# Packing the second layer's eight value groups into one PSUM bank: padded value layout, accumulated value matmuls, and a single evacuate, transpose and normalise path

A Trainium2 kernel in raw Bass, reviewed for correctness before it was run.

## The reference

~~~python
import numpy as np
import jax
import jax.numpy as jnp
def _softmax(x, axis=-1):
    return jax.nn.softmax(x, axis=axis)
def _gelu(x):
    return jax.nn.gelu(x, approximate=True)
def _silu(x):
    return jax.nn.silu(x)
def _sigmoid(x):
    return jax.nn.sigmoid(x)
def _layernorm(x, axis=-1, eps=1e-05):
    m = jnp.mean(x, axis=axis, keepdims=True)
    v = jnp.var(x, axis=axis, keepdims=True)
    return (x - m) / jnp.sqrt(v + eps)
def _scatter_add(tgt, idx, src, axis=0):
    return tgt.at[idx].add(src)
def _segment_sum(src, seg, n):
    return jax.ops.segment_sum(src, seg, n)
kernel_name = 'mk_flamingo_gated_d2_seqx_r8_9cfdcd'
def setup_inputs(seed: int=0):
    np.random.seed(seed)
    _w = jnp.asarray
    def _rec_inputs():
        import jax
        import jax.numpy as jnp
        _rk = jax.random.key(seed)
        x = 7.22e-05 + 1 * jax.random.normal(jax.random.fold_in(_rk, 1), (16, 128, 256), jnp.float32)
        _lenS = 128 - jax.random.randint(jax.random.fold_in(_rk, 7), (16,), 0, max(1, 128 // 4) + 1, jnp.int32)
        _lenS2 = 128 - jax.random.randint(jax.random.fold_in(_rk, 8), (16,), 0, max(1, 128 // 4) + 1, jnp.int32)
        _ctx_512P = jax.random.normal(jax.random.fold_in(_rk, 11), (16, 16, 64), jnp.float32)
        _ctx_512c = jax.random.dirichlet(jax.random.fold_in(_rk, 511), 0.3 * jnp.ones((16,), jnp.float32), (16, 128))
        _ctx_512t = jnp.einsum('bsk,bkd->bsd', _ctx_512c, _ctx_512P)
        _ctx_512t = _ctx_512t * jax.lax.rsqrt(jnp.mean(jnp.square(_ctx_512t)) + 1e-12) * 0.953939
        ctx_512 = -0.000514642 + 1.00011 * (_ctx_512t + 0.3 * jax.random.normal(jax.random.fold_in(_rk, 611), (16, 128, 64), jnp.float32))
        _g = jax.random.normal(jax.random.fold_in(_rk, 9001), (2, 2), jnp.float32)
        _g = jnp.sign(_g) * jnp.maximum(jnp.abs(_g), 1.0) + (_g == 0) * 1.0
        g_xattn = _g[0]
        g_ffn = _g[1]
        return (x, ctx_512, g_xattn, g_ffn)
    x, ctx_512, g_xattn, g_ffn = _rec_inputs()
    def _L0_xattn_setup():
        import jax, jax.numpy as jnp
        import numpy as np
        import math
        D_MODEL = 256
        N_HEADS = 16
        N_GROUPS = 4
        HEADS_PER_GROUP = N_HEADS // N_GROUPS
        HEAD_DIM = D_MODEL // N_HEADS
        B, S = (2, 256)
        key = jax.random.key(seed)
        k1, k2, k3, k4, k5 = jax.random.split(key, 5)
        q = jax.random.normal(k1, (B, S, D_MODEL), dtype=jnp.float32)
        k = jax.random.normal(k2, (B, S, N_GROUPS * HEAD_DIM), dtype=jnp.float32)
        v = jax.random.normal(k3, (B, S, N_GROUPS * HEAD_DIM), dtype=jnp.float32)
        lim = 1.0 / math.sqrt(D_MODEL)
        Wc = jax.random.uniform(k4, (D_MODEL, D_MODEL), minval=-lim, maxval=lim, dtype=jnp.float32)
        bc = jax.random.uniform(k5, (D_MODEL,), minval=-lim, maxval=lim, dtype=jnp.float32)
        return {'q': q, 'k': k, 'v': v, 'Wc': Wc, 'bc': bc}
    _L0_xattn_all = _L0_xattn_setup()
    _L0_xattn_in = {k: v for k, v in _L0_xattn_all.items() if k in ('Wc', 'bc')}
    del _L0_xattn_all
    def _L0_ffn_setup():
        import jax, jax.numpy as jnp
        import numpy as np
        def _sparsify_2to4(h):
            B, S, I = h.shape
            g = h.reshape(B, S, I // 4, 4)
            a = jnp.abs(g)
            _, idx = jax.lax.top_k(a, 2)
            pos = jnp.arange(4)
            mask = (pos == idx[..., 0:1]) | (pos == idx[..., 1:2])
            return (g * mask.astype(g.dtype)).reshape(B, S, I)
        key = jax.random.key(seed)
        k1, k2, k3, k4 = jax.random.split(key, 4)
        B, S, H, I = (4, 256, 256, 1024)
        x = jax.random.normal(k1, (B, S, H), dtype=jnp.float32)
        w_gate = jax.random.normal(k2, (H, I), dtype=jnp.float32) / np.sqrt(H)
        w_up = jax.random.normal(k3, (H, I), dtype=jnp.float32) / np.sqrt(H)
        w_down = jax.random.normal(k4, (I, H), dtype=jnp.float32) / np.sqrt(I)
        return {'x': x, 'w_gate': w_gate, 'w_up': w_up, 'w_down': w_down}
    _L0_ffn_all = _L0_ffn_setup()
    _L0_ffn_in = {k: v for k, v in _L0_ffn_all.items() if k in ('w_gate', 'w_up', 'w_down')}
    del _L0_ffn_all
    def _L1_xattn_setup():
        import jax, jax.numpy as jnp
        import numpy as np
        import math
        NUM_Q_HEADS = 32
        NUM_KV_HEADS = 8
        key = jax.random.key(seed)
        k1, k2, k3 = jax.random.split(key, 3)
        B, S, E = (2, 256, 256)
        kv_E = NUM_KV_HEADS * (E // NUM_Q_HEADS)
        q = jax.random.normal(k1, (B, S, E), dtype=jnp.float32)
        k = jax.random.normal(k2, (B, S, kv_E), dtype=jnp.float32)
        v = jax.random.normal(k3, (B, S, kv_E), dtype=jnp.float32)
        return {'q': q, 'k': k, 'v': v}
    _L1_xattn_all = _L1_xattn_setup()
    _L1_xattn_in = {k: v for k, v in _L1_xattn_all.items() if k in ()}
    del _L1_xattn_all
    def _L1_ffn_setup():
        import jax, jax.numpy as jnp
        import numpy as np
        B, S, DIM = (2, 256, 256)
        INTER = 176
        E = 8
        K = 2
        SHARED = 1
        ROUTE_SCALE = 1.0
        def _expert(xt, w1, w2, w3, cw=None):
            h = jax.nn.silu((xt @ w1.T).astype(jnp.float32)) * (xt @ w3.T).astype(jnp.float32)
            if cw is not None:
                h = cw[:, None] * h
            return h.astype(xt.dtype) @ w2.T
        key = jax.random.key(seed)
        ks = jax.random.split(key, 9)
        bf = lambda k, shape: (jax.random.normal(k, shape, dtype=jnp.float32) * 0.02).astype(jnp.bfloat16)
        return {'x': jax.random.normal(ks[0], (B, S, DIM), dtype=jnp.float32).astype(jnp.bfloat16), 'gate_w': jax.random.normal(ks[1], (E, DIM), dtype=jnp.float32) * 0.02, 'gate_b': jax.random.normal(ks[2], (E,), dtype=jnp.float32) * 0.01, 'w1': bf(ks[3], (E, INTER, DIM)), 'w2': bf(ks[4], (E, DIM, INTER)), 'w3': bf(ks[5], (E, INTER, DIM)), 'sw1': bf(ks[6], (SHARED * INTER, DIM)), 'sw2': bf(ks[7], (DIM, SHARED * INTER)), 'sw3': bf(ks[8], (SHARED * INTER, DIM))}
    _L1_ffn_all = _L1_ffn_setup()
    _L1_ffn_in = {k: v for k, v in _L1_ffn_all.items() if k in ('gate_w', 'gate_b', 'w1', 'w2', 'w3', 'sw1', 'sw2', 'sw3')}
    del _L1_ffn_all
    return {'x': x, 'ctx_512': ctx_512, 'g_xattn': g_xattn, 'g_ffn': g_ffn, 'L0_xattn_Wc': _L0_xattn_in['Wc'], 'L0_xattn_bc': _L0_xattn_in['bc'], 'L0_ffn_w_gate': _L0_ffn_in['w_gate'], 'L0_ffn_w_up': _L0_ffn_in['w_up'], 'L0_ffn_w_down': _L0_ffn_in['w_down'], 'L1_ffn_gate_w': _L1_ffn_in['gate_w'], 'L1_ffn_gate_b': _L1_ffn_in['gate_b'], 'L1_ffn_w1': _L1_ffn_in['w1'], 'L1_ffn_w2': _L1_ffn_in['w2'], 'L1_ffn_w3': _L1_ffn_in['w3'], 'L1_ffn_sw1': _L1_ffn_in['sw1'], 'L1_ffn_sw2': _L1_ffn_in['sw2'], 'L1_ffn_sw3': _L1_ffn_in['sw3']}
def reference(x, ctx_512, g_xattn, g_ffn, L0_xattn_Wc, L0_xattn_bc, L0_ffn_w_gate, L0_ffn_w_up, L0_ffn_w_down, L1_ffn_gate_w, L1_ffn_gate_b, L1_ffn_w1, L1_ffn_w2, L1_ffn_w3, L1_ffn_sw1, L1_ffn_sw2, L1_ffn_sw3):
    import jax
    import jax.numpy as jnp
    def _L0_xattn_ref(q, k, v, Wc, bc):
        import jax, jax.numpy as jnp
        import numpy as np
        import math
        D_MODEL = 256
        N_HEADS = 16
        N_GROUPS = 4
        HEADS_PER_GROUP = N_HEADS // N_GROUPS
        HEAD_DIM = D_MODEL // N_HEADS
        B, S = (2, 256)
        b, s, _ = q.shape
        qh = q.reshape(b, s, N_GROUPS, HEADS_PER_GROUP, HEAD_DIM).transpose(0, 2, 3, 1, 4)
        kh = k.reshape(b, s, N_GROUPS, HEAD_DIM).transpose(0, 2, 1, 3)
        vh = v.reshape(b, s, N_GROUPS, HEAD_DIM).transpose(0, 2, 1, 3)
        scale = 1.0 / math.sqrt(HEAD_DIM)
        scores = jnp.einsum('bghsd,bgtd->bghst', qh, kh) * scale
        probs = jax.nn.softmax(scores, axis=-1)
        out = jnp.einsum('bghst,bgtd->bghsd', probs, vh)
        out = out.transpose(0, 3, 1, 2, 4).reshape(b, s, D_MODEL)
        return out @ Wc.T + bc
    def _L0_ffn_ref(x, w_gate, w_up, w_down):
        import jax, jax.numpy as jnp
        import numpy as np
        def _sparsify_2to4(h):
            B, S, I = h.shape
            g = h.reshape(B, S, I // 4, 4)
            a = jnp.abs(g)
            _, idx = jax.lax.top_k(a, 2)
            pos = jnp.arange(4)
            mask = (pos == idx[..., 0:1]) | (pos == idx[..., 1:2])
            return (g * mask.astype(g.dtype)).reshape(B, S, I)
        h = jax.nn.silu(jnp.einsum('bsh,hi->bsi', x, w_gate)) * jnp.einsum('bsh,hi->bsi', x, w_up)
        h_sparse = _sparsify_2to4(h)
        return jnp.einsum('bsi,ih->bsh', h_sparse, w_down)
    def _L1_xattn_ref(q, k, v):
        import jax, jax.numpy as jnp
        import numpy as np
        import math
        NUM_Q_HEADS = 32
        NUM_KV_HEADS = 8
        B, S, E = q.shape
        H, KV = (NUM_Q_HEADS, NUM_KV_HEADS)
        D = E // H
        G = H // KV
        scale = math.sqrt(D)
        qh = q.reshape(B, S, KV, G, D).transpose(0, 2, 3, 1, 4)
        kh = k.reshape(B, S, KV, D).transpose(0, 2, 1, 3)
        vh = v.reshape(B, S, KV, D).transpose(0, 2, 1, 3)
        scores = jnp.einsum('bkgsd,bktd->bkgst', qh, kh) / scale
        weights = jax.nn.softmax(scores, axis=-1)
        out = jnp.einsum('bkgst,bktd->bkgsd', weights, vh)
        return out.transpose(0, 3, 1, 2, 4).reshape(B, S, E)
    def _L1_ffn_ref(x, gate_w, gate_b, w1, w2, w3, sw1, sw2, sw3):
        import jax, jax.numpy as jnp
        import numpy as np
        B, S, DIM = (2, 256, 256)
        INTER = 176
        E = 8
        K = 2
        SHARED = 1
        ROUTE_SCALE = 1.0
        def _expert(xt, w1, w2, w3, cw=None):
            h = jax.nn.silu((xt @ w1.T).astype(jnp.float32)) * (xt @ w3.T).astype(jnp.float32)
            if cw is not None:
                h = cw[:, None] * h
            return h.astype(xt.dtype) @ w2.T
        Bx, Sx, D = x.shape
        xt = x.reshape(-1, D)
        T = xt.shape[0]
        scores = xt.astype(jnp.float32) @ gate_w.T
        scores = jnp.sqrt(jax.nn.softplus(scores))
        biased = scores + gate_b
        _, idx = jax.lax.top_k(biased, K)
        weights = jnp.take_along_axis(scores, idx, axis=1) * ROUTE_SCALE
        cw = jnp.einsum('tk,tke->te', weights, jax.nn.one_hot(idx, E, dtype=jnp.float32))
        y = jnp.zeros((T, D), dtype=xt.dtype)
        for e in range(E):
            y = y + _expert(xt, w1[e], w2[e], w3[e], cw[:, e])
        z = _expert(xt, sw1, sw2, sw3)
        return (y + z).reshape(Bx, Sx, D)
    x = x + jnp.tanh(g_xattn[0]) * _L0_xattn_ref(_layernorm(x, axis=-1), ctx_512, ctx_512, L0_xattn_Wc, L0_xattn_bc)
    x = x + jnp.tanh(g_ffn[0]) * _L0_ffn_ref(_layernorm(x, axis=-1), L0_ffn_w_gate, L0_ffn_w_up, L0_ffn_w_down)
    x = x + jnp.tanh(g_xattn[1]) * _L1_xattn_ref(_layernorm(x, axis=-1), ctx_512, ctx_512)
    x = x + jnp.tanh(g_ffn[1]) * _L1_ffn_ref(_layernorm(x, axis=-1), L1_ffn_gate_w, L1_ffn_gate_b, L1_ffn_w1, L1_ffn_w2, L1_ffn_w3, L1_ffn_sw1, L1_ffn_sw2, L1_ffn_sw3)
    return x
_drawn_inputs = setup_inputs
def setup_inputs(seed=0):
    import zlib
    import numpy as np
    out = dict(_drawn_inputs(seed))
    spreads = {'g_ffn': (-1.0, 0.6)}
    factors = {'L1_ffn_gate_w': 4.297,
     'L1_ffn_gate_b': 8.0,
     'L1_ffn_w1': 3.741,
     'L1_ffn_w2': 3.654,
     'L1_ffn_w3': 3.664,
     'L1_ffn_sw1': 5.124,
     'L1_ffn_sw2': 5.081,
     'L1_ffn_sw3': 5.065}
    for name, (base, spread) in spreads.items():
        noise = np.random.default_rng([zlib.crc32(name.encode()), seed]).standard_normal(out[name].shape)
        drawn = base * np.exp(spread * noise) if base else spread * noise
        out[name] = jnp.asarray(drawn.astype(out[name].dtype))
    for name, factor in factors.items():
        out[name] = (out[name] * factor).astype(out[name].dtype)
    return out
~~~

## The kernel before

This version passed the check below.

Parts that the change does not touch are left out, as marked.

~~~python
from contextlib import ExitStack
import numpy as np
import concourse.bass as bass
from concourse import mybir
ALU = mybir.AluOpType
ACT = mybir.ActivationFunctionType
F32 = mybir.dt.float32
F32R = mybir.dt.float32r
BF16 = mybir.dt.bfloat16
AX = mybir.AxisListType
def flamingo_block(nc, x, ctx_kv, ctx_t, g_x, g_f, wc_t, bc, w_up, w_down, gate_w_t, gate_b, w13, w2, out):
    B, T, D = x.shape
    C = ctx_kv.shape[2]
    P = 128
    assert T == P and D == 2 * P and C == 64
    KT = D // P
    G0, HD0 = 4, 16
    G1, HD1 = 8, 8
    HPG = 4
    BLK = 32
    I0 = w_down.shape[0]
    E = gate_b.shape[0]
    EI = 176
    I1 = (E + 1) * EI
    NT1 = -(-I1 // P)
    PAIR = 2 * EI
    EPS = 1e-5
    NS = 4
    RND = B // NS
    assert I0 == 8 * P and E == 8
    ctx = ExitStack()
    with ctx:
        def sb(name, shape, dt=F32):
            return ctx.enter_context(nc.sbuf_tensor(name, shape, dt))
        def sem(name):
            return ctx.enter_context(nc.semaphore(name))
# ... lines 37 to 52 left out
        neg_half = sb("neg_half", [P, 1])
        half = sb("half", [P, E])
        tie = sb("tie", [P, 2, E, E], BF16)
        xr = [sb(f"xr_{s}", [P, D]) for s in range(NS)]
        v1 = [sb(f"v1_{s}", [P, G1, BLK]) for s in range(NS)]
        x0 = [sb(f"x0_{b}", [P, D]) for b in range(2)]
        y = sb("y", [P, D])
        ct = [sb(f"ct_{b}", [P, C]) for b in range(2)]
        v0 = [sb(f"v0_{b}", [P, G0, BLK]) for b in range(2)]
        k0a = [sb(f"k0a_{s}", [P, G0, T], F32R) for s in range(2)]
        k0b = [sb(f"k0b_{s}", [P, G0, T], F32R) for s in range(2)]
        k1 = [sb(f"k1_{s}", [P, G1, T], F32R) for s in range(2)]
        a_stat = sb("a_stat", [P, 6])
        a_mv = sb("a_mv", [P, 2])
        a_ve = sb("a_ve", [P, 1])
        a_rs = sb("a_rs", [P, 1])
        a_xn = sb("a_xn", [P, D])
        q0a = sb("q0a", [P, HPG, G0, BLK])
        q0b = sb("q0b", [P, HPG, G0, BLK])
        q1 = sb("q1", [P, HPG, G1, BLK])
        qt = [sb(f"qt{b}", [P, 2, HPG * T], F32R) for b in range(2)]
        pt = sb("pt", [P, G1, HPG * T])
        ot = sb("ot", [P, 2, HPG * T])
        rec = sb("rec", [P, HPG, G1])
        on = sb("on", [P, D])
        ao_hi = sb("ao_hi", [P, KT, P], F32R)
        ao_lo = sb("ao_lo", [P, KT, P], F32R)
# ... lines 80 to 86 left out
        HW = NT1 * P
# ... lines 88 to 92 left out
        CH = 512
        NG = CH // 4
# ... lines 95 to 101 left out
        cmp = sb("cmp", [P, 2, E, E], BF16)
        rank = sb("rank", [P, E])
        cw = [sb(f"cw{b}", [P, E]) for b in range(2)]
        half_bank = [[ctx.enter_context(nc.psum_tensor(f"bank{h}{b}", [P, 512], F32)) for b in range(2)]
                     for h in range(4)]
        QK, PV, UP, DOWN = half_bank
        kd0a = nc.dram_tensor("kd0a", (G0, 2, HD0, B * T), F32, kind="Internal").ap()
        kd0b = nc.dram_tensor("kd0b", (G0, HD0, B * T), F32, kind="Internal").ap()
        kd1 = nc.dram_tensor("kd1", (G1, 3, HD1, B * T), F32, kind="Internal").ap()
        names = """
        ld_kt ld_small ld_up ld_down ld_wc ld_w13 ld_w2 scratch_k0 scratch_k1
        c_mem c_sel c_oh c_tg c_hi c_kh c_kl c_lo c_vec
        xb_done v0_done v1_done
        a_stats a_mvd a_veps a_rstd a_norm a_q_hi a_q_hi2 a_q_lo a_qt_ps a_qt_ps2 a_qt a_qt2
        a_m a_r a_mt_ps a_mt_ps2 a_mt a_mt2 a_mclear a_s a_e
        a_pv a_pv2 a_ot a_ot2 a_otT a_otT2 a_rec a_rec2 a_on a_on2 a_onT a_aohi a_aolo a_proj a_out
        f_stats f_mvd f_veps f_rstd f_norm f_xt_ps f_at_hi f_at_lo
        f_g0 f_u0 f_g1 f_u1 f_sg0 f_sg1 f_h0 f_h1
        f_gx1 f_ux1 f_sgx1 f_hx1 f_gx2 f_ux2 f_sgx2 f_hx2 f_gx3 f_ux3 f_sgx3 f_hx3
        f_abs0 f_abs1 f_pairs0 f_pairs1 f_first0 f_first1 f_second0 f_second1 f_cmp0 f_cmp1 f_lead0 f_lead1 f_cmp2 f_cmp3 f_rank f_keep0 f_keep1 f_hm0 f_hm1
        f_sh f_ro f_lg f_sgs f_hs f_r2 f_r3 f_r4 f_r5 f_r6 f_r7 f_r8 f_r9 f_r11 f_cw
        f_t0 f_t1 f_t2 f_t3 f_th0 f_th1 f_th2 f_th3 f_tl0 f_tl1 f_tl2 f_tl3 f_y f_out
        """.split()
        S = {n: sem(n) for n in names}
        ld_x = [sem(f"ld_x{b}") for b in range(2)]
        ld_ct = [sem(f"ld_ct{b}") for b in range(2)]
        ld_k0 = [sem(f"ld_k0{s}") for s in range(2)]
        ld_k1 = [sem(f"ld_k1{s}") for s in range(2)]
        st_y = sem("st_y")
        def wait(eng, name, n):
            eng.wait_ge(S[name], n + 1)
# ... lines 133 to 145 left out
        PLACE = {
# ... lines 147 to 165 left out
        def rounds(eng, halves, weights=None):
            def slot(p, t, first=0):
                now = []
                for h in range(first, 4):
                    q, k = (p, t - h) if t >= h else (p - 1, t - h + 2 * NS)
                    if not (isinstance(q, int) and q < 0):
                        now.append(((h, k // NS), halves[h](q, k % NS, k // NS)))
# ... lines 173 to 193 left out
        G = [G0, G1]
        HD = [HD0, HD1]
        @block.sync
        def _(sp):
# ... lines 198 to 203 left out
            def load_x(i, s):
                sp.dma_start(x0[s][:, :], x[i]).then_inc(ld_x[s], 16)
                sp.dma_start(ct[s][:, :], ctx_kv[i]).then_inc(ld_ct[s], 16)
            def load_k0(i, s):
                for g in range(G0):
# ... lines 209 to 220 left out
            for g in range(G0):
                for a in range(2):
                    sp.dma_start(kd0a[g, a], kh[HD0 * g:HD0 * (g + 1), :].bitcast(F32)).then_inc(S["scratch_k0"], 16)
            sp.wait_ge(S["c_kl"], 1)
            sp.dma_start(kd0b.rearrange("g d n -> (g d) n"), kl.bitcast(F32)).then_inc(S["scratch_k0"], 16)
# ... lines 226 to 230 left out
            for g in range(G1):
                for a in range(3):
                    part = (kh, kh, kl)[a]
                    sp.dma_start(kd1[g, a], part[HD1 * g:HD1 * (g + 1), :].bitcast(F32)).then_inc(S["scratch_k1"], 16)
            sp.wait_ge(S["scratch_k1"], 16 * 3 * G1)
            for s in range(2):
                load_k1(s, s)
            def store(p, s):
                wait(sp, "f_out", 2 * NS * p + NS + s)
                sp.dma_start(out[NS * p + s], y[:, :]).then_inc(st_y, 16)
            def body(p, last=False):
                for s in range(NS):
                    n, i, b = halves_index(p, s, 0)
                    if not (isinstance(p, int) and p == 0):
                        store(p - 1, s)
                    if not (last and s >= 2):
                        wait(sp, "a_norm", n)
                        wait(sp, "xb_done", i)
                        wait(sp, "v0_done", i)
                        wait(sp, "v1_done", i)
                        load_x(i + 2, b)
                    if not (last and s >= 2):
                        wait_part(sp, "a_s", n, 8)
                        load_k0(i + 2, b)
                for s in range(NS):
                    n, i, b = halves_index(p, s, 1)
                    if not (last and s >= 2):
                        wait_part(sp, "a_s", n, 8)
                        load_k1(i + 2, b)
            body(0)
            with sp.Fori(1, RND - 1) as p:
                body(p)
            body(RND - 1, last=True)
            for s in range(NS):
                store(RND - 1, s)
            sp.wait_ge(st_y, 16 * B)
        @block.gpsimd
        def _(pool):
            for t in (q0a, q0b, q1):
                pool.memset(t[:, :, :, :], 0.0).then_inc(S["c_mem"], 1)
            for t in (pt[:, 0:4, :], w2_r[:, NT1 - 1, :].bitcast(F32)):
                pool.memset(t, 0.0).then_inc(S["c_mem"], 1)
            for t in (*v0, *v1):
                pool.memset(t[:, :, :], 0.0).then_inc(S["c_mem"], 1)
            pool.memset(ident[:, :], 0.0).then_inc(S["c_mem"], 1)
            pool.memset(neg_half[:, :], -0.5).then_inc(S["c_mem"], 1)
            pool.memset(half[:, :], 0.5).then_inc(S["c_mem"], 1)
            pool.memset(tie[:, :, :, :], 0.0).then_inc(S["c_mem"], 1)
            pool.wait_ge(S["c_mem"], 15)
            pool.affine_select(out=ident[:, :], in_=ident[:, :], compare_op=ALU.not_equal, fill=1.0,
                               base=0, pattern=[[-1, P]], channel_multiplier=1).then_inc(S["c_sel"], 1)
            for half_, row in ((0, HD0), (2, 3 * HD1)):
                v = pt[:, half_, :].rearrange("p (g t) -> p g t", g=4)
                pool.affine_select(out=v, in_=v, compare_op=ALU.not_equal, fill=1.0, base=-row,
                                   pattern=[[-BLK, 4], [0, T]], channel_multiplier=1).then_inc(S["c_sel"], 1)
            for t, d in (*((t, HD0) for t in v0), *((t, HD1) for t in v1)):
                pool.memset(t[:, :, d:d + 1], 1.0).then_inc(S["c_sel"], 1)
            pool.affine_select(out=tie[:, 0], in_=tie[:, 0], compare_op=ALU.is_ge, fill=1.0,
                               base=0, pattern=[[-1, E], [1, E]], channel_multiplier=0).then_inc(S["c_sel"], 1)
            pool.affine_select(out=tie[:, 1], in_=tie[:, 1], compare_op=ALU.is_ge, fill=1.0,
                               base=0, pattern=[[1, E], [-1, E]], channel_multiplier=0).then_inc(S["c_sel"], 1)
            pool.wait_ge(S["c_vec"], 1)
            def rstd(pre, n, mv, ve, rs):
                wait_alone(pool, pre + "mvd", n)
                pool.tensor_scalar(ve[:, :], mv[:, 1:2], EPS, None, ALU.add).then_inc(S[pre + "veps"], 1)
                wait(pool, pre + "veps", n)
                pool.tensor_tensor(rs[:, :], ve[:, :], neg_half[:, :], ALU.pow).then_inc(S[pre + "rstd"], 1)
            def attention_1(p, s, L):
                yield 0
                n, i, b = halves_index(p, s, L)
                rstd("a_", n, a_mv, a_ve, a_rs)
                yield 1
                wait(pool, "a_q_hi", n)
                d = HD[L]
                q = q0a if L == 0 else q1
                xv = a_xn[:, :].rearrange("p (g j d) -> p j g d", g=G[L], j=HPG)
                pool.tensor_tensor(q[:, :, :, d:2 * d], xv, q[:, :, :, 0:d], ALU.subtract).then_inc(S["a_q_lo"], 1)
                yield 2
                if L == 0:
                    pool.wait_ge(ld_x[b], 16 * use(p, s))
                    wait_before(pool, "f_out", n, NS)
                    pool.tensor_tensor(xr[s][:, :], x0[b][:, :], bcg[:, :], ALU.add).then_inc(S["xb_done"], 1)
                    wait_alone(pool, "a_pv", n, 2 if s >= 2 else 2 + NS)
                    pool.wait_ge(ld_ct[b], 16 * use(p, s))
                    pool.tensor_copy(v0[b][:, :, 0:HD0], ct[b][:, :].rearrange("p (g d) -> p g d", g=G0))\
                        .then_inc(S["v0_done"], 1)
                    wait_alone(pool, "a_pv2", i, NS)
                    pool.tensor_copy(v1[s][:, :, 0:HD1], ct[b][:, :].rearrange("p (g d) -> p g d", g=G1))\
                        .then_inc(S["v1_done"], 1)
            def attention_2(p, s, L):
                yield 1
                n, i, b = halves_index(p, s, L)
                if L == 1:
                    wait_alone(pool, "a_mt_ps2", i)
                    pool.memset(q1[:, :, :, 3 * HD1:3 * HD1 + 1], 0.0).then_inc(S["a_mclear"], 1)
            def losers_and_leads(c, i):
                wait_alone(pool, f"f_first{c}", i)
                pool.tensor_scalar(lose[:, :, :, 1], lose[:, :, :, 0], -1.0, 1.0, ALU.mult, ALU.add)\
                    .then_inc(S[f"f_second{c}"], 1)
                wait(pool, f"f_cmp{c}", i)
                pool.tensor_tensor(lead[:, :, 0], both[:, 0, :], both[:, 1, :], ALU.subtract)
                pool.tensor_tensor(lead[:, :, 1], both[:, 1, :], both[:, 0, :], ALU.subtract)\
                    .then_inc(S[f"f_lead{c}"], 1)
            def drop(c, i, b):
                wait(pool, f"f_keep{c}", i)
                h = hid[b][:, CH * c:CH * (c + 1)]
                pool.tensor_tensor(h, h, keep[:, c, :], ALU.mult).then_inc(S[f"f_hm{c}"], 1)
            def ffn_1(p, s, L):
                yield 0
# ... lines 340 to 346 left out
                if L == 1:
# ... lines 348 to 360 left out
                    wait(pool, "f_r7", i)
                    pool.tensor_tensor(rt[:, 8, :], rt[:, 6, :], half[:, :], ALU.pow).then_inc(S["f_r8"], 1)
                    wait(pool, "f_r8", i)
                    pool.tensor_tensor(rt[:, 9, :], rt[:, 8, :], gb[:, :], ALU.add).then_inc(S["f_r11"], 1)
# ... lines 365 to 381 left out
        def _(act):
            act.dma_start(wc_raw, wc_t.rearrange("(k p) n -> p k n", p=P)).then_inc(S["ld_wc"], 16)
            act.wait_ge(S["ld_kt"], 16)
            act.activation(kh, kt_raw, ACT.Copy).then_inc(S["c_kh"], 1)
            for k in range(KT):
                act.dma_start(up_raw[k], w_up[k * P:(k + 1) * P, :]).then_inc(S["ld_up"], 16)
            act.wait_ge(S["ld_small"], 16 * 5)
            act.activation(tg[:, :], graw[:, :], ACT.Tanh).then_inc(S["c_tg"], 1)
            act.activation(gate_hi[:, :, :], gate_raw[:, :, :], ACT.Copy).then_inc(S["c_hi"], 1)
            act.wait_ge(S["ld_wc"], 16)
            act.activation(wc_hi[:, :, :], wc_raw, ACT.Copy).then_inc(S["c_hi"], 1)
            def round_ffn_0_weights(t):
                if t == 0:
                    act.wait_ge(S["ld_up"], 16 * KT)
                    for k in range(KT):
                        act.activation(up_hi[:, k, :], up_raw[k], ACT.Copy).then_inc(S["c_hi"], 1)
                if t == 2:
                    act.wait_ge(S["scratch_k1"], 16 * 3 * G1)
                    act.wait_ge(S["ld_down"], 16)
                    act.activation(down_hi[:, :, :], down_raw, ACT.Copy).then_inc(S["c_hi"], 1)
            def attention_1(p, s, L):
                yield 1
                n, i, b = halves_index(p, s, L)
                d = HD[L]
                wait(act, "a_norm", n)
                xv = a_xn[:, :].rearrange("p (g j d) -> p j g d", g=G[L], j=HPG)
                wait_before(act, "a_mt_ps", n)
                if L and s:
                    wait(act, "a_mt_ps2", i - 1)
                if L == 0:
                    act.activation(q0a[:, :, :, 0:d].bitcast(F32R), xv, ACT.Copy).then_inc(S["a_q_hi"], 1)
                    act.activation(q0b[:, :, :, 0:d].bitcast(F32R), xv, ACT.Copy).then_inc(S["a_q_hi2"], 1)
                else:
                    act.activation(q1[:, :, :, 0:d].bitcast(F32R), xv, ACT.Copy).then_inc(S["a_q_hi"], 1)
                    act.activation(q1[:, :, :, 2 * d:3 * d].bitcast(F32R), xv, ACT.Copy).then_inc(S["a_q_hi2"], 1)
                yield 2
                wait(act, "a_qt_ps", n)
                act.activation(qt[b][:, 0, :], QK[0][:, :], ACT.Copy).then_inc(S["a_qt"], 1)
                if L == 1:
                    wait(act, "a_qt_ps2", i)
                    act.activation(qt[b][:, 1, :], QK[1][:, :], ACT.Copy).then_inc(S["a_qt2"], 1)
            def attention_2(p, s, L):
                yield 0
# ... lines 425 to 427 left out
                if L == 0:
                    act.activation(qt[b][:, 1, :], PV[0][:, :], ACT.Copy).then_inc(S["a_mt"], 1)
                else:
                    act.activation(qt[b][:, 0, :], PV[0][:, :], ACT.Copy).then_inc(S["a_mt"], 1)
                    wait(act, "a_mt_ps2", i)
                    act.activation(qt[b][:, 1, :], PV[1][:, :], ACT.Copy).then_inc(S["a_mt2"], 1)
                step = 8 // G[L]
                for g in range(G[L]):
                    yield 2 + g * step
                    wait_part(act, "a_s", n, step * (g + 1))
                    act.activation(pt[:, g, :], PV[g % 2][:, :], ACT.Exp, scale=float(HD[L]) ** -0.5)\
                       .then_inc(S["a_e"], step)
                yield 10
                wait(act, "a_pv", n)
                act.activation(ot[:, 0, :], PV[0][:, :], ACT.Copy).then_inc(S["a_ot"], 1)
                if L == 1:
                    wait(act, "a_pv2", i)
                    act.activation(ot[:, 1, :], PV[1][:, :], ACT.Copy).then_inc(S["a_ot2"], 1)
                yield 12
                if L == 0:
                    wait(act, "a_onT", i)
                    act.activation(ao_hi[:, :, :], PV[0][:, 0:D].rearrange("p (k t) -> p k t", k=KT), ACT.Copy)\
                       .then_inc(S["a_aohi"], 1)
            def ffn_1(p, s, L):
                yield 2
                n, i, b = halves_index(p, s, L)
                wait(act, "f_xt_ps", n)
                act.activation(at_hi[b][:, :, :], UP[0][:, 0:D].rearrange("p (k t) -> p k t", k=KT), ACT.Copy)\
                   .then_inc(S["f_at_hi"], 1)
                if L == 0:
                    for c in range(2):
                        yield (5, 11)[c]
                        wait(act, f"f_g{c}", i if c else n)
# ... lines 461 to 483 left out
            def hidden_t(n, t, b, cols):
                wait(act, f"f_t{t}", n)
                act.activation(ht_hi[:, 4 * t:4 * t + cols // P, :],
                               DOWN[b][:, 0:cols].rearrange("p (k t) -> p k t", t=P), ACT.Copy)\
                   .then_inc(S[f"f_th{t}"], 1)
            def ffn_2(p, s, L):
# ... lines 490 to 496 left out
                    hidden_t(i, 3, 1, P)
                    for q in range(1, 4):
                        yield 4 * q
                        wait(act, f"f_gx{q}", i)
                        r = PAIR * (q % 2)
                        act.activation(sg[b][:, r:r + PAIR], DOWN[0][:, 0:PAIR], ACT.Silu)\
                           .then_inc(S[f"f_sgx{q}"], 1)
                    yield 15
                    for t in range(2):
                        hidden_t(n, t, t, 4 * P)
                    yield 18
                    hidden_t(i, 2, 0, 4 * P)
            rounds(act, (attention_1, attention_2, ffn_1, ffn_2), round_ffn_0_weights)
        @block.tensor
        def _(pe):
            pe.wait_ge(S["c_sel"], 11)
            pe.wait_ge(S["c_mem"], 15)
            def product(o, a_hi, a_lo, w_hi, w_lo, first, last, free=False):
                pe.matmul(o, a_hi, w_hi, start=first, stop=False, skip_group_check=free)
                if w_lo is not None:
                    pe.matmul(o, a_hi, w_lo, start=False, stop=False, skip_group_check=free)
                return pe.matmul(o, a_lo, w_hi, start=False, stop=last, skip_group_check=free)
            def turn(o, src, count):
                for k in range(count):
                    last = pe.transpose(o[:, P * k:P * (k + 1)], src(k), ident[:, :])
                return last
            def attention_1(p, s, L):
                yield 2
                n, i, b = halves_index(p, s, L)
                tiles = G[L] // 4
                step = 8 // G[L]
                if L == 1:
# ... lines 529 to 533 left out
                if L == 0:
                    turn(QK[0], lambda j: q0a[:, j].rearrange("p g b -> p (g b)"), HPG).then_inc(S["a_qt_ps"], 1)
                else:
                    wait(pe, "a_q_hi2", n)
                    turn(QK[0], lambda j: q1[:, j, 0:4].rearrange("p g b -> p (g b)"), HPG).then_inc(S["a_qt_ps"], 1)
                    turn(QK[1], lambda j: q1[:, j, 4:8].rearrange("p g b -> p (g b)"), HPG).then_inc(S["a_qt_ps2"], 1)
                k_ = (k0a if L == 0 else k1)[b]
                order = [(j, t) for t in range(tiles) for j in range(HPG)]
                for m, (j, t) in enumerate(order):
                    yield 3 + m * step
# ... lines 544 to 550 left out
                    pe.matmul(QK[(1 + m) % 2][:, :], qt[b][:, t, P * j:P * (j + 1)],
                              k_[:, 4 * t:4 * t + 4, :].rearrange("p g t -> p (g t)"), start=True, stop=True)\
                      .then_inc(S["a_m"], step)
            def attention_2(p, s, L):
                yield 0
                n, i, b = halves_index(p, s, L)
                tiles = G[L] // 4
                step = 8 // G[L]
                wait_before(pe, "a_out", n)
                wait_part(pe, "a_r", n, 8)
                if L == 0:
                    wait(pe, "a_q_hi2", n)
                    turn(PV[0], lambda j: q0b[:, j].rearrange("p g b -> p (g b)"), HPG).then_inc(S["a_mt_ps"], 1)
                else:
                    turn(PV[0], lambda j: q1[:, j, 0:4].rearrange("p g b -> p (g b)"), HPG).then_inc(S["a_mt_ps"], 1)
                    turn(PV[1], lambda j: q1[:, j, 4:8].rearrange("p g b -> p (g b)"), HPG).then_inc(S["a_mt_ps2"], 1)
                for g in range(G[L]):
                    yield 2 + g * step
# ... lines 569 to 572 left out
                    if g >= 2:
                        wait_part(pe, "a_e", n, step * (g - 1))
                    o = PV[g % 2][:, :]
                    if L == 0:
                        pe.matmul(o, k0a[b][:, g, :], qt[b][:, 0, :], start=True, stop=False)
                        last = pe.matmul(o, k0b[b][:, g, :], qt[b][:, 1, :], start=False, stop=True)
                    else:
                        last = pe.matmul(o, k1[b][:, g, :], qt[b][:, g // 4, :], start=True, stop=True)
                    last.then_inc(S["a_s"], step)
                yield 10
                wait(pe, "v0_done" if L == 0 else "v1_done", i)
                vv = v0[b] if L == 0 else v1[s]
                wait_part(pe, "a_e", n, 8)
                for t in range(tiles):
                    for g in range(4):
                        last = pe.matmul(PV[t][BLK * g:BLK * (g + 1), :], vv[:, 4 * t + g, :], pt[:, 4 * t + g, :],
                                         start=True, stop=True)
                    last.then_inc(S["a_pv" if t == 0 else "a_pv2"], 1)
                yield 11
                wait(pe, "a_ot", n)
                turn(PV[1] if L == 0 else PV[0], lambda j: ot[:, 0, P * j:P * (j + 1)], HPG).then_inc(S["a_otT"], 1)
                if L == 1:
                    wait(pe, "a_ot2", i)
                    turn(PV[1], lambda j: ot[:, 1, P * j:P * (j + 1)], HPG).then_inc(S["a_otT2"], 1)
                else:
                    yield 12
                    wait(pe, "a_on", n)
                    turn(PV[0], lambda k: on[:, P * k:P * (k + 1)], KT).then_inc(S["a_onT"], 1)
                    yield 13
                    wait(pe, "a_aohi", i)
                    wait(pe, "a_aolo", i)
                    if isinstance(p, int) and p == 0 and s == 0:
                        pe.wait_ge(S["c_hi"], 2)
                        pe.wait_ge(S["c_lo"], 2)
                    for k in range(KT):
                        last = product(PV[1][:, 0:D], ao_hi[:, k, :], ao_lo[:, k, :], wc_hi[:, k, :], wc_lo[:, k, :],
                                       k == 0, k == KT - 1)
                    last.then_inc(S["a_proj"], 1)
            def gate_or_up(o, b, q, off, name):
                for k in range(KT):
                    w = w13_r[:, k, 2 * PAIR * q + off:2 * PAIR * q + off + PAIR]
                    last = product(o[:, 0:PAIR], at_hi[b][:, k, :], at_lo[b][:, k, :], w, None, k == 0, k == KT - 1)
                last.then_inc(S[name + ("0" if q == 0 else f"x{q}")], 1)
            def ffn_1(p, s, L):
                yield 1
# ... lines 618 to 624 left out
                if s if L == 0 else not s:
                    wait(pe, "f_h1", i - 1 if L == 0 else NS * p + NS - 1)
                else:
                    wait_before(pe, "f_h0", n)
                wait(pe, "f_norm", n)
                turn(UP[0], lambda k: f_xn[:, P * k:P * (k + 1)], KT).then_inc(S["f_xt_ps"], 1)
                yield 3
                wait(pe, "f_at_hi", n)
                wait(pe, "f_at_lo", n)
                if L == 0:
                    for c in range(2):
                        yield (3, 7)[c]
                        for b_, off, name in ((0, 0, "f_g"), (1, I0, "f_u")):
# ... lines 638 to 641 left out
                            for k in range(KT):
                                w = slice(off + CH * c, off + CH * (c + 1))
                                last = product(UP[b_][:, :], at_hi[b][:, k, :], at_lo[b][:, k, :],
                                               up_hi[:, k, w], up_lo[:, k, w], k == 0, k == KT - 1)
                            last.then_inc(S[f"{name}{c}"], 1)
                else:
                    for k in range(KT):
                        last = product(UP[1][:, 0:E], at_hi[b][:, k, :], at_lo[b][:, k, :], gate_hi[:, k, :],
                                       gate_lo[:, k, :], k == 0, k == KT - 1)
                    last.then_inc(S["f_ro"], 1)
                    yield 4
                    c0 = 2 * E * EI
                    for k in range(KT):
                        last = product(UP[0][:, 0:2 * EI], at_hi[b][:, k, :], at_lo[b][:, k, :],
                                       w13_r[:, k, c0:c0 + 2 * EI], None, k == 0, k == KT - 1)
                    last.then_inc(S["f_sh"], 1)
                    yield 7
                    wait(pe, "f_lg", i)
# ... lines 660 to 732 left out
        def _(dve):
            dve.wait_ge(S["c_kh"], 1)
            dve.tensor_tensor(kl, kt_raw, kh.bitcast(F32), ALU.subtract).then_inc(S["c_kl"], 1)
            for s in range(2):
                dve.memset(k0a[s][:, :, :].bitcast(F32), 0.0).then_inc(S["c_oh"], 1)
            dve.wait_ge(S["c_sel"], 3)
            for s in range(2):
                one_hot = [pt[:, h, :].rearrange("p (g t) -> p g t", g=4) for h in (0, 2)]
                dve.tensor_copy(k0b[s][:, :, :], one_hot[0]).then_inc(S["c_oh"], 1)
                for t in range(2):
                    last = dve.tensor_copy(k1[s][:, 4 * t:4 * t + 4, :], one_hot[1])
                last.then_inc(S["c_oh"], 1)
            dve.wait_ge(S["c_tg"], 1)
            dve.tensor_scalar(bcg[:, :], bcg[:, :], tg[:, 0:1], None, ALU.mult).then_inc(S["c_vec"], 1)
            dve.wait_ge(S["c_hi"], 2)
            dve.tensor_tensor(gate_lo[:, :, :], gate_raw[:, :, :], gate_hi[:, :, :].bitcast(F32), ALU.subtract)\
# ... lines 749 to 768 left out
            def norm_apply(pre, n, src, mv, rs, xn):
                wait(dve, pre + "rstd", n)
                dve.tensor_scalar(xn[:, :], src[:, :], mv[:, 0:1], rs[:, :], ALU.subtract, ALU.mult)\
                   .then_inc(S[pre + "norm"], 1)
            def attention_1(p, s, L):
# ... lines 774 to 778 left out
                else:
                    src = xr[s]
                    wait(dve, "f_out", n - NS)
                norm("a_", n, src, a_stat, a_mv, a_rs, a_xn)
                yield 1
# ... lines 784 to 786 left out
                step = 8 // G[L]
                order = [(j, t) for t in range(G[L] // 4) for j in range(HPG)]
                for m, (j, t) in enumerate(order):
                    yield 3 + m * step
                    wait_part(dve, "a_m", n, step * (m + 1))
                    if L == 0:
                        o = q0b[:, j, :, HD0:HD0 + 1].rearrange("p g o -> p (g o)")
                    else:
                        o = q1[:, j, 4 * t:4 * t + 4, 3 * HD1:3 * HD1 + 1].rearrange("p g o -> p (g o)")
                    dve.tensor_reduce(o, QK[(1 + m) % 2][:, :].rearrange("p (g t) -> p g t", t=T), AX.X, ALU.max,
                                      negate=True).then_inc(S["a_r"], step)
            def attention_2(p, s, L):
                yield 11
                n, i, b = halves_index(p, s, L)
                d = HD[L]
                for t in range(G[L] // 4):
                    wait(dve, "a_otT" if t == 0 else "a_otT2", n if t == 0 else i)
                    o = (PV[1] if L == 0 else PV[t])[:, :].rearrange("p (j g b) -> p j g b", j=HPG, g=4)
                    r = rec[:, :, 4 * t:4 * t + 4]
                    dve.reciprocal(r, o[:, :, :, d:d + 1].rearrange("p j g o -> p j (g o)"))\
                       .then_inc(S["a_rec" if t == 0 else "a_rec2"], 1)
                    wait(dve, "a_rec" if t == 0 else "a_rec2", n if t == 0 else i)
                    ov = on[:, :].rearrange("p (g j d) -> p j g d", g=G[L], j=HPG)[:, :, 4 * t:4 * t + 4, :]
                    dve.tensor_tensor(ov, o[:, :, :, 0:d], r.unsqueeze(3).broadcast_to([P, HPG, 4, d]), ALU.mult)\
                       .then_inc(S["a_on" if t == 0 else "a_on2"], 1)
                if L == 0:
                    yield 12
                    wait(dve, "a_aohi", i)
                    dve.tensor_tensor(ao_lo[:, :, :], PV[0][:, 0:D].rearrange("p (k t) -> p k t", k=KT),
                                      ao_hi[:, :, :].bitcast(F32), ALU.subtract).then_inc(S["a_aolo"], 1)
                    yield 14
                    wait(dve, "a_proj", i)
                    wait(dve, "xb_done", i)
                    dve.scalar_tensor_tensor(out=xr[s][:, :], in0=PV[1][:, 0:D], scalar=tg[:, 0:1], in1=xr[s][:, :],
                                             op0=ALU.mult, op1=ALU.add).then_inc(S["a_out"], 1)
                else:
                    yield 14
                    wait(dve, "a_on2", i)
                    dve.scalar_tensor_tensor(out=xr[s][:, :], in0=on[:, :], scalar=tg[:, 1:2], in1=xr[s][:, :],
                                             op0=ALU.mult, op1=ALU.add).then_inc(S["a_out"], 1)
            def expert_pair(o, b, q, m, x=""):
                wait(dve, f"f_sg{x}{q}", m)
                wait(dve, f"f_u{x}{q}", m)
                for k in range(2):
                    e = 2 * q + k
                    r = PAIR * (q % 2) + EI * k
                    last = dve.scalar_tensor_tensor(
                        out=hid[b][:, EI * e:EI * (e + 1)], in0=o[:, EI * k:EI * (k + 1)],
                        scalar=cw[b][:, e:e + 1], in1=sg[b][:, r:r + EI], op0=ALU.mult, op1=ALU.mult)
                last.then_inc(S[f"f_h{x}{q}"], 1)
            def sparsify(c, n, i, b, last_step):
                cols = slice(CH * c, CH * (c + 1))
                if c:
# ... lines 840 to 855 left out
                dve.tensor_tensor(keep[:, c, :].rearrange("p (n a e) -> p n a e", a=2, e=2),
                                  lead[:, :, :].unsqueeze(3).broadcast_to([P, NG, 2, 2]), lose[:, :, :, :],
                                  ALU.is_ge).then_inc(S[f"f_keep{c}"], 1)
            def ffn_1(p, s, L):
                yield 0
                n, i, b = halves_index(p, s, L)
                src = xr[s]
                wait(dve, "a_out", n)
                norm("f_", n, src, f_stat, f_mv, f_rs, f_xn)
                yield 1
# ... lines 866 to 884 left out
                else:
# ... lines 886 to 903 left out
                    dve.scalar_tensor_tensor(out=cw[b][:, :], in0=rank[:, :], scalar=1.5, in1=rt[:, 8, :],
                                             op0=ALU.is_lt, op1=ALU.mult).then_inc(S["f_cw"], 1)
                    yield 14
                    wait(dve, "f_cw", i)
# ... lines 908 to 913 left out
            def ffn_2(p, s, L):
                yield 0
                n, i, b = halves_index(p, s, L)
                if L == 0:
# ... lines 918 to 924 left out
                    dve.scalar_tensor_tensor(out=xr[s][:, :], in0=DOWN[1][:, 0:D], scalar=tg[:, 2:3], in1=xr[s][:, :],
                                             op0=ALU.mult, op1=ALU.add).then_inc(S["f_out"], 1)
                else:
                    yield 1
# ... lines 929 to 941 left out
                    dve.scalar_tensor_tensor(out=y[:, :], in0=DOWN[1][:, 0:D], scalar=tg[:, 3:4], in1=xr[s][:, :],
                                             op0=ALU.mult, op1=ALU.add).then_inc(S["f_out"], 1)
            rounds(dve, (attention_1, attention_2, ffn_1, ffn_2), split_ffn_0_weights)
_IN = ["x", "ctx_kv", "ctx_t", "g_x", "g_f", "wc_t", "bc", "w_up", "w_down", "gate_w_t", "gate_b", "w13", "w2"]
def kernel(x, ctx_512, g_xattn, g_ffn, L0_xattn_Wc, L0_xattn_bc, L0_ffn_w_gate, L0_ffn_w_up, L0_ffn_w_down,
# ... lines 947 to 949 left out
    E, EI, D = L1_ffn_w1.shape
# ... lines 951 to 963 left out
    args = [nc.dram_tensor(f"in_{k}", arrays[f"in_{k}"].shape, mybir.dt.from_np(arrays[f"in_{k}"].dtype),
                           kind="ExternalInput").ap() for k in _IN]
    out = nc.dram_tensor("out", arrays["in_x"].shape, F32, kind="ExternalOutput").ap()
# ... lines 967 to 969 left out
~~~

## The change

Layer 1 has eight KV groups of head dim 8, so each group needs only nine of the 32 rows its value matmul writes. The change puts groups 4 to 7 sixteen columns further along in the zero-padded `v1` tile and accumulates both sets of four groups into the same bank. One ScalarE copy and one set of four transposes then serve all eight groups, as they already do for layer 0. The second-half semaphores (`a_pv2`, `a_ot2`, `a_otT2`, `a_rec2`, `a_on2`) go away, and VectorE reads both halves out of one transposed bank.

~~~diff
--- before.py
+++ after.py
@@ -17,8 +17,9 @@
     G0, HD0 = 4, 16
     G1, HD1 = 8, 8
     HPG = 4
     BLK = 32
+    ROW = BLK // 2
     I0 = w_down.shape[0]
     E = gate_b.shape[0]
     EI = 176
     I1 = (E + 1) * EI
@@ -113,9 +114,9 @@
         c_mem c_sel c_oh c_tg c_hi c_kh c_kl c_lo c_vec
         xb_done v0_done v1_done
         a_stats a_mvd a_veps a_rstd a_norm a_q_hi a_q_hi2 a_q_lo a_qt_ps a_qt_ps2 a_qt a_qt2
         a_m a_r a_mt_ps a_mt_ps2 a_mt a_mt2 a_mclear a_s a_e
-        a_pv a_pv2 a_ot a_ot2 a_otT a_otT2 a_rec a_rec2 a_on a_on2 a_onT a_aohi a_aolo a_proj a_out
+        a_pv a_ot a_otT a_rec a_on a_onT a_aohi a_aolo a_proj a_out
         f_stats f_mvd f_veps f_rstd f_norm f_xt_ps f_at_hi f_at_lo
         f_g0 f_u0 f_g1 f_u1 f_sg0 f_sg1 f_h0 f_h1
         f_gx1 f_ux1 f_sgx1 f_hx1 f_gx2 f_ux2 f_sgx2 f_hx2 f_gx3 f_ux3 f_sgx3 f_hx3
         f_abs0 f_abs1 f_pairs0 f_pairs1 f_first0 f_first1 f_second0 f_second1 f_cmp0 f_cmp1 f_lead0 f_lead1 f_cmp2 f_cmp3 f_rank f_keep0 f_keep1 f_hm0 f_hm1
@@ -282,10 +283,13 @@
             for half_, row in ((0, HD0), (2, 3 * HD1)):
                 v = pt[:, half_, :].rearrange("p (g t) -> p g t", g=4)
                 pool.affine_select(out=v, in_=v, compare_op=ALU.not_equal, fill=1.0, base=-row,
                                    pattern=[[-BLK, 4], [0, T]], channel_multiplier=1).then_inc(S["c_sel"], 1)
-            for t, d in (*((t, HD0) for t in v0), *((t, HD1) for t in v1)):
-                pool.memset(t[:, :, d:d + 1], 1.0).then_inc(S["c_sel"], 1)
+            for t in v0:
+                pool.memset(t[:, :, HD0:HD0 + 1], 1.0).then_inc(S["c_sel"], 1)
+            for t in v1:
+                for r in range(2):
+                    pool.memset(t[:, 4 * r:4 * r + 4, ROW * r + HD1:ROW * r + HD1 + 1], 1.0).then_inc(S["c_sel"], 1)
             pool.affine_select(out=tie[:, 0], in_=tie[:, 0], compare_op=ALU.is_ge, fill=1.0,
                                base=0, pattern=[[-1, E], [1, E]], channel_multiplier=0).then_inc(S["c_sel"], 1)
             pool.affine_select(out=tie[:, 1], in_=tie[:, 1], compare_op=ALU.is_ge, fill=1.0,
                                base=0, pattern=[[1, E], [-1, E]], channel_multiplier=0).then_inc(S["c_sel"], 1)
@@ -313,11 +317,14 @@
                     wait_alone(pool, "a_pv", n, 2 if s >= 2 else 2 + NS)
                     pool.wait_ge(ld_ct[b], 16 * use(p, s))
                     pool.tensor_copy(v0[b][:, :, 0:HD0], ct[b][:, :].rearrange("p (g d) -> p g d", g=G0))\
                         .then_inc(S["v0_done"], 1)
-                    wait_alone(pool, "a_pv2", i, NS)
-                    pool.tensor_copy(v1[s][:, :, 0:HD1], ct[b][:, :].rearrange("p (g d) -> p g d", g=G1))\
-                        .then_inc(S["v1_done"], 1)
+                    wait_alone(pool, "a_pv", n, NS)
+                    cv = ct[b][:, :].rearrange("p (g d) -> p g d", g=G1)
+                    for r in range(2):
+                        last = pool.tensor_copy(v1[s][:, 4 * r:4 * r + 4, ROW * r:ROW * r + HD1],
+                                                cv[:, 4 * r:4 * r + 4, :])
+                    last.then_inc(S["v1_done"], 1)
             def attention_2(p, s, L):
                 yield 1
                 n, i, b = halves_index(p, s, L)
                 if L == 1:
@@ -439,11 +446,8 @@
                        .then_inc(S["a_e"], step)
                 yield 10
                 wait(act, "a_pv", n)
                 act.activation(ot[:, 0, :], PV[0][:, :], ACT.Copy).then_inc(S["a_ot"], 1)
-                if L == 1:
-                    wait(act, "a_pv2", i)
-                    act.activation(ot[:, 1, :], PV[1][:, :], ACT.Copy).then_inc(S["a_ot2"], 1)
                 yield 12
                 if L == 0:
                     wait(act, "a_onT", i)
                     act.activation(ao_hi[:, :, :], PV[0][:, 0:D].rearrange("p (k t) -> p k t", k=KT), ACT.Copy)\
@@ -508,9 +512,9 @@
                     hidden_t(i, 2, 0, 4 * P)
             rounds(act, (attention_1, attention_2, ffn_1, ffn_2), round_ffn_0_weights)
         @block.tensor
         def _(pe):
-            pe.wait_ge(S["c_sel"], 11)
+            pe.wait_ge(S["c_sel"], 15)
             pe.wait_ge(S["c_mem"], 15)
             def product(o, a_hi, a_lo, w_hi, w_lo, first, last, free=False):
                 pe.matmul(o, a_hi, w_hi, start=first, stop=False, skip_group_check=free)
                 if w_lo is not None:
@@ -584,18 +588,15 @@
                 vv = v0[b] if L == 0 else v1[s]
                 wait_part(pe, "a_e", n, 8)
                 for t in range(tiles):
                     for g in range(4):
-                        last = pe.matmul(PV[t][BLK * g:BLK * (g + 1), :], vv[:, 4 * t + g, :], pt[:, 4 * t + g, :],
-                                         start=True, stop=True)
-                    last.then_inc(S["a_pv" if t == 0 else "a_pv2"], 1)
+                        last = pe.matmul(PV[0][BLK * g:BLK * (g + 1), :], vv[:, 4 * t + g, :], pt[:, 4 * t + g, :],
+                                         start=t == 0, stop=t == tiles - 1, skip_group_check=True)
+                last.then_inc(S["a_pv"], 1)
                 yield 11
                 wait(pe, "a_ot", n)
-                turn(PV[1] if L == 0 else PV[0], lambda j: ot[:, 0, P * j:P * (j + 1)], HPG).then_inc(S["a_otT"], 1)
-                if L == 1:
-                    wait(pe, "a_ot2", i)
-                    turn(PV[1], lambda j: ot[:, 1, P * j:P * (j + 1)], HPG).then_inc(S["a_otT2"], 1)
-                else:
+                turn(PV[1], lambda j: ot[:, 0, P * j:P * (j + 1)], HPG).then_inc(S["a_otT"], 1)
+                if L == 0:
                     yield 12
                     wait(pe, "a_on", n)
                     turn(PV[0], lambda k: on[:, P * k:P * (k + 1)], KT).then_inc(S["a_onT"], 1)
                     yield 13
@@ -798,18 +799,21 @@
             def attention_2(p, s, L):
                 yield 11
                 n, i, b = halves_index(p, s, L)
                 d = HD[L]
-                for t in range(G[L] // 4):
-                    wait(dve, "a_otT" if t == 0 else "a_otT2", n if t == 0 else i)
-                    o = (PV[1] if L == 0 else PV[t])[:, :].rearrange("p (j g b) -> p j g b", j=HPG, g=4)
-                    r = rec[:, :, 4 * t:4 * t + 4]
-                    dve.reciprocal(r, o[:, :, :, d:d + 1].rearrange("p j g o -> p j (g o)"))\
-                       .then_inc(S["a_rec" if t == 0 else "a_rec2"], 1)
-                    wait(dve, "a_rec" if t == 0 else "a_rec2", n if t == 0 else i)
-                    ov = on[:, :].rearrange("p (g j d) -> p j g d", g=G[L], j=HPG)[:, :, 4 * t:4 * t + 4, :]
-                    dve.tensor_tensor(ov, o[:, :, :, 0:d], r.unsqueeze(3).broadcast_to([P, HPG, 4, d]), ALU.mult)\
-                       .then_inc(S["a_on" if t == 0 else "a_on2"], 1)
+                wait(dve, "a_otT", n)
+                half = G[L] // 4
+                o = PV[1][:, :].rearrange("p (j g t b) -> p t j g b", j=HPG, g=4, t=half)
+                r = rec[:, :, 0:G[L]].rearrange("p j (t g) -> p t j g", t=half)
+                for t in range(half):
+                    last = dve.reciprocal(r[:, t], o[:, t, :, :, d:d + 1].rearrange("p j g o -> p j (g o)"))
+                last.then_inc(S["a_rec"], 1)
+                wait(dve, "a_rec", n)
+                ov = on[:, :].rearrange("p (t g j d) -> p t j g d", t=half, g=4, j=HPG)
+                for t in range(half):
+                    last = dve.tensor_tensor(ov[:, t], o[:, t, :, :, 0:d],
+                                             r[:, t].unsqueeze(3).broadcast_to([P, HPG, 4, d]), ALU.mult)
+                last.then_inc(S["a_on"], 1)
                 if L == 0:
                     yield 12
                     wait(dve, "a_aohi", i)
                     dve.tensor_tensor(ao_lo[:, :, :], PV[0][:, 0:D].rearrange("p (k t) -> p k t", k=KT),
@@ -820,9 +824,9 @@
                     dve.scalar_tensor_tensor(out=xr[s][:, :], in0=PV[1][:, 0:D], scalar=tg[:, 0:1], in1=xr[s][:, :],
                                              op0=ALU.mult, op1=ALU.add).then_inc(S["a_out"], 1)
                 else:
                     yield 14
-                    wait(dve, "a_on2", i)
+                    wait(dve, "a_on", n)
                     dve.scalar_tensor_tensor(out=xr[s][:, :], in0=on[:, :], scalar=tg[:, 1:2], in1=xr[s][:, :],
                                              op0=ALU.mult, op1=ALU.add).then_inc(S["a_out"], 1)
             def expert_pair(o, b, q, m, x=""):
                 wait(dve, f"f_sg{x}{q}", m)
~~~

## The check

The check is the build for the chip, then a run in the instruction-level simulator with its race detector on. The run must end, and the outputs must be finite and agree with the reference within bounds. The ways it can end:

A. it passes
B. a data race: two accesses to the same memory (SBUF, PSUM or DRAM) that nothing orders, a PSUM bank conflict among them
C. a semaphore race: a wait that different increments can meet, or an increment or clear that is not ordered with a wait and can change what the wait sees
D. deadlock or hang: instructions wait on each other for ever, whether the build finds the cycle, the simulator stops, or the run times out
E. NaN or inf turns up in an output or on the way
F. wrong values: finite, but they differ from the reference by more than the check allows
G. a read of memory that was never written or still holds another tile's data, or an access out of bounds
H. the build refuses the kernel: no space, an operand or instruction that the hardware rules do not allow, or a check of the builder such as low-precision accumulation
I. the chip stops the program with an error

## The review, before the run

**PSUM accumulation in `PV[0]` (the riskiest place).** For L=1 the order is t=0 with g=0..3 (`start=t == 0`), then t=1 with g=0..3 accumulating. Four groups are therefore open at once in one bank.
- Each group writes `BLK * g:BLK * (g + 1)`, exactly one 32-partition quadrant. The Trainium skill's PSUM page says that a first matmul clears bits over its bank times the quadrants it writes, and that groups in different quadrants are independent. So g=3's start does not clear g=0's bits, and t=1 adds.
- The group bookkeeping is bypassed by `skip_group_check=True`, which `product` already uses as an option.
- If the simulator cleared the whole bank, groups 0–2 would lose their sums and the reciprocal would give inf. That is the one assumption no visible line closes.

**Row layout.** Group 4t+g has values in columns 16t..16t+7 of `v1` and its 1.0 at 16t+8.
- Nine rows fit in `ROW` = 16. All other columns are zero from the initial memset, and nothing writes them later.
- Adding t=1 to t=0 rows adds 0 × a finite exp. Result row: 32g + 16t + b.

**Transposed read.** `turn` puts row r of head j at column 128j + r.
- `"p (j g t b) -> p t j g b"` gives 128j + 32g + 16t + b for L=1. For L=0, t=1 and b=32, so the old view is kept.
- The denominator sits at b=d: 8 for L=1, 16 for L=0.
- `rec` holds [j, 4t+g].
- `ov` is `(t g j d)`, the old `(g j d)` with g split.
- After indexing t, operands have the same three free dimensions as before. The five-dimensional view exists only before indexing.
- `half` is local to VectorE's `attention_2`, so GpSimd's `half` tensor is untouched.

**Bank reuse.**
- `PV[0]` and `PV[1]` are free of scores because PE waits for `a_e` 8.
- ACT reads `PV[0]`, then PE waits for `a_ot` and transposes into `PV[1]`.
- VectorE reads `PV[1]` after `a_otT`.
- The next half is held by `wait_before(pe, "a_out", n)`, and `a_out` follows `a_on`.
- In L=0, `PV[1]` is overwritten by the projection only after `a_on` and `a_aolo`.

**`ot`, `rec`, `on`.**
- The next `ot` write needs `a_pv` of the next half, which follows the earlier transposes on PE.
- `rec` is waited for through `a_rec` on the last reciprocal.
- L=1's residual add now waits for `a_on` at n.
- Putting the increment only on the last of several operations has precedent on VectorE (`k1` copies, `expert_pair`) and on GpSimd (`lead`).

**Counts.**
- `c_sel`: 1 ident + 2 one-hot + 2 `v0` + 4×2 `v1` + 2 tie = 15, matching PE's new wait. The wait for 3 on VectorE still covers the first three.
- `c_mem`: 3+2+6+4 = 15, unchanged.
- `a_pv`, `a_ot`, `a_otT`, `a_rec` and `a_on` each rise once per half, so waits indexed by n are right. `v1_done` still rises once per sequence.

**`v1[s]` reuse.** Its last reader is layer 1 of the previous round.
- With n = 8p+s for L=0, that half is 8(p-1)+4+s = n-4, which is `wait_alone(pool, "a_pv", n, NS)`.
- `a_pv` now follows both t passes, so it covers the reads of all eight groups.
- In round 0 the index is s-4, the same negative value as the old i-NS.
- PE produced this count three slots earlier, so no cycle appears.

**GpSimd writes.** The ones and the copied values are disjoint columns, both after the `c_mem` wait. PE waits for `c_sel` 15 and `v1_done`. The second `ct` read is covered by `v1_done` before the reload.

**Remaining names.** No visible line uses a removed semaphore. A leftover use in an omitted line would stop the build.

**Numerics.** The sums are the same, plus exact zeros.

**Least trust:** the interleaved start flags in `PV[0]`.

Chances: A 89%, B 2%, C 1%, D 1%, E 2%, F 2%, G 1%, H 2%, I 0%.

Forecast: A.

## The result

The version passed the check. It also gave the right result on a Trainium2 chip.

## Which parts matter

Each of these was run through the same check:

- the change without its part at lines 117 to 287 (from `a_pv a_pv2 a_ot a_ot2 a_otT a_otT2 a_rec a_rec2 a_on a_on2 a_onT a_aoh`) of the kernel before: deadlocked ("DeadlockException: Deadlock detected! / simulate(): machine quiescent with 16 timeline(s) still parked — deadlock: /   core 0 I-140: parked on SemWait { wait: SyncWait { sync_type: semaphore, id: 140, ant_name: Some("a_s"), wait_mode: sem_ge_imm, wait_value: Some(8), wait_reg: None }, receive_overhead_ns: 0 }")

## Why

**The accumulation in `PV[0]`.** In layer 1, PE issues t=0 for g=0..3 with `start=t == 0`, then t=1 for g=0..3 without it.
- Four sums are open in one bank at once. Each is confined to `PV[0][BLK * g:BLK * (g + 1), :]`, which is one 32-partition quadrant.
- The PSUM page of the Trainium skill says that a first matmul clears written-bits only in the quadrants it writes, so the start of g=3 leaves g=0 intact and t=1 adds.
- Under a bank-wide clear, t=1 would overwrite rows 32g+0..8 of g=0..2 with its zero products. Row 32g+8 is the denominator, and its reciprocal would be inf. The passing check and the right chip result speak against that.
- Two groups in different rows of one quadrant would break if t=1 carried its own start: its write covers all 32 rows and replaces the first set with zeros (not run).

**Row placement.** `v1` holds values at `ROW * r` to `ROW * r + HD1` and the one at `ROW * r + HD1`: columns 0..8 for r=0 and 16..24 for r=1. All other columns stay at the initial zero. In layer 1 each output row that VectorE reads therefore gets one real product and one exact zero, since `pt` is finite.

**The view after the transpose.** Row 32g+16t+b of head j lands at column 128j+32g+16t+b of `PV[1]`, which is `"p (j g t b) -> p t j g b"`. For layer 0, t has size one and b has size 32. Writing `(j t g b)` instead would, in layer 1, put the normalised outputs of six of the eight groups in the place of another group (not run).

**The count on `c_sel`.** GpSimd now raises it 1 (ident) + 2 (one-hot) + 2 (`v0`) + 8 (`v1`) + 2 (`tie`) = 15 times, and PE waits with `pe.wait_ge(S["c_sel"], 15)`.
- The run without the part at lines 117 to 287 keeps the old loop of ones, which gives 1 + 2 + 6 + 2 = 11 increments against a wait for 15. It deadlocked.
- In code order, PE's wait stands at the top of its block, ahead of every matmul. The increments of `a_s` come later, in PE's `attention_2`.
- The printed waiter, `a_s` at 8, fits SP's `wait_part(sp, "a_s", n, 8)` in the first half. SP then waits for PE, and PE waits for increments that GpSimd never issues. The message prints one of the parked timelines, and PE's is not among the text, so this chain is derived from the code.

**Reuse.**
- PE transposes `ot` into `PV[1]` only after `wait(pe, "a_ot", n)`. The preceding `wait_part(pe, "a_e", n, 8)` has already freed both banks of scores.
- VectorE reads after `wait(dve, "a_otT", n)`, and `wait_before(pe, "a_out", n)` holds the next half.
- `v1[s]` is rewritten after `wait_alone(pool, "a_pv", n, NS)`. With n = 8p+s, that names half 8(p-1)+4+s, which is layer 1 of the previous round for the same s. Its `a_pv` follows both t passes. An increment left inside the t loop would have counted twice in layer 1 and let this wait, and ScalarE's copy, go early (not run).

**Not settled.** The deadlock comes before any value is compared, so that run says nothing about the placement of the ones. No run removed `skip_group_check=True`, the row offset, the start condition or the new view on its own.

## On a chip

The simulator follows the written-bits of PSUM, but whether silicon clears them per quadrant is a matter for a chip run; the PSUM page of the Trainium skill states that rule from measurement and adds that a mistake there gives wrong numbers and no error. This version also gave the right result on a Trainium2 chip, which closes the point for the run shown; nothing shown speaks of its speed.

## The review in hindsight

The forecast of A was right. Two steps decided it. The first was working out the written-bits by quadrant: "g=3's start does not clear g=0's bits, and t=1 adds". The second was the sum "1 ident + 2 one-hot + 2 `v0` + 4×2 `v1` + 2 tie = 15, matching PE's new wait".

The run with the memset part left out bears the second step out. It falls back to 11 increments and deadlocks against the wait for 15.

The review also said openly that the quadrant rule was the one assumption that no visible line closed, and it named the result to expect if the rule were false. The check and the chip run later answered that. The index n-4 for `v1[s]` was worked out and not taken on trust. There is no real flaw to record.

## What to carry to other kernels

When a change splits one setup instruction into several, count the increments again and compare the sum with every wait on that semaphore; here a wait for 15 with only 11 increments was never met and the kernel deadlocked, and the tool may print a waiter far from the cause. When several accumulations share a PSUM bank, check that the output of each first matmul that carries the start flag stays in quadrants that no other open sum uses, and that later passes of the same open sum do not carry the start flag. Rows packed into one quadrant also need exact zeros in the operand columns that belong to the other set.
